# A change to a kernel

A Trainium2 kernel in raw Bass for eight cores. Each change is traced through the code before it is run; then its result is given, and at the end why.

## The inputs

From the reference program:

~~~python
kernel_name = 'mk_sandwich_d1_jaxref_2048_10ede5'
def setup_inputs(seed: int = 0):
    np.random.seed(seed)
    _w = jnp.asarray
    def _L0_attn_setup():
        import jax, jax.numpy as jnp
        import numpy as np
        EPS = 0.0001
        NEG_BIAS = 0.01
        key = jax.random.key(seed)
        ks = jax.random.split(key, 9)
        B, L, D_MODEL, HALF = (4, 4096, 2048, 32)
        return {'u': jax.random.normal(ks[0], (B, L, D_MODEL), dtype=jnp.float32), 'Lambda_unconstrained_re': jax.random.normal(ks[1], (HALF,), dtype=jnp.float32) * 0.1 - 1.0, 'Lambda_im': jax.random.normal(ks[2], (HALF,), dtype=jnp.float32) * 3.0, 'B_re': jax.random.normal(ks[3], (HALF, D_MODEL), dtype=jnp.float32) * 0.02, 'B_im': jax.random.normal(ks[4], (HALF, D_MODEL), dtype=jnp.float32) * 0.02, 'C_re': jax.random.normal(ks[5], (D_MODEL, HALF), dtype=jnp.float32) * 0.05, 'C_im': jax.random.normal(ks[6], (D_MODEL, HALF), dtype=jnp.float32) * 0.05, 'D': jax.random.normal(ks[7], (D_MODEL,), dtype=jnp.float32) * 0.1, 'log_Delta': jax.random.uniform(ks[8], (2 * HALF,), minval=-3.0, maxval=-1.0, dtype=jnp.float32)}
    _L0_attn_in = _L0_attn_setup()
    def _L0_ffn_setup():
        import jax, jax.numpy as jnp
        import numpy as np
        DIM = 2048
        HID = 5632
        ZERO_POINT = 128.0
        def _qlinear(x, wq, scale):
            W = (wq.astype(jnp.float32) - ZERO_POINT) * scale[:, None]
            return jnp.einsum('bsd,hd->bsh', x, W)
        key = jax.random.key(seed)
        ks = jax.random.split(key, 7)
        B, S = (4, 2048)
        sg = jax.random.uniform(ks[1], (HID,)) * (0.02 / np.sqrt(DIM)) + 0.0001
        su = jax.random.uniform(ks[3], (HID,)) * (0.02 / np.sqrt(DIM)) + 0.0001
        sd = jax.random.uniform(ks[5], (DIM,)) * (0.02 / np.sqrt(HID)) + 0.0001
        return {'x': jax.random.normal(ks[0], (B, S, DIM), dtype=jnp.float32), 'wq_gate': jax.random.randint(ks[2], (HID, DIM), 0, 256, dtype=jnp.int32), 's_gate': sg, 'wq_up': jax.random.randint(ks[4], (HID, DIM), 0, 256, dtype=jnp.int32), 's_up': su, 'wq_down': jax.random.randint(ks[6], (DIM, HID), 0, 256, dtype=jnp.int32), 's_down': sd}
    _L0_ffn_in = _L0_ffn_setup()
    _d = {
        "L0_attn_u": _L0_attn_in["u"],
        "L0_attn_Lambda_unconstrained_re": _L0_attn_in["Lambda_unconstrained_re"],
        "L0_attn_Lambda_im": _L0_attn_in["Lambda_im"],
        "L0_attn_B_re": _L0_attn_in["B_re"],
        "L0_attn_B_im": _L0_attn_in["B_im"],
        "L0_attn_C_re": _L0_attn_in["C_re"],
        "L0_attn_C_im": _L0_attn_in["C_im"],
        "L0_attn_D": _L0_attn_in["D"],
        "L0_attn_log_Delta": _L0_attn_in["log_Delta"],
        "L0_ffn_wq_gate": _L0_ffn_in["wq_gate"],
        "L0_ffn_s_gate": _L0_ffn_in["s_gate"],
        "L0_ffn_wq_up": _L0_ffn_in["wq_up"],
        "L0_ffn_s_up": _L0_ffn_in["s_up"],
        "L0_ffn_wq_down": _L0_ffn_in["wq_down"],
        "L0_ffn_s_down": _L0_ffn_in["s_down"],
    }
    _x0 = _d["L0_attn_u"]
    _d["L0_attn_u"] = jax.random.normal(jax.random.fold_in(jax.random.key(seed), 1), (4, 4096, 2048), dtype=_x0.dtype)
    del _x0
    return _d
~~~

## The kernel

This version passes the check below. Parts that the changes do not touch are left out, as marked.

~~~python
import contextlib
import numpy as np
import concourse.bass as bass
import concourse.mybir as mybir
from concourse.bass_utils import run_bass_kernel_spmd
# ... lines 6 to 12 stand in the diff
HID = 5632
NCH = 32
T = 2048
# ... lines 16 to 21 stand in the diff
NP = len(PASS)
NO = tuple(n // 128 for n in PASS)
OT = tuple(sum(NO[:i]) for i in range(NP))
BLK = 256
# ... lines 26 to 38 left out
def build_program():
    nc = bass.Bass("TRN2", target_bir_lowering=False)
    d_in = {}
    def din(name, shape, dt):
        d_in[name] = nc.dram_tensor(name, shape, dt, kind="ExternalInput").ap()
# ... lines 44 to 60 left out
    ARENA = 207 * KB
    arena = st.enter_context(nc.sbuf_tensor("arena", [128, ARENA], U8)).ap()
    def vf32(off_kb, n):
        off = int(off_kb * KB)
        assert off % 4 == 0 and off + 4 * n <= ARENA, (off_kb, n)
        return arena[:, off:off + 4 * n].bitcast(F32)
# ... lines 67 to 70 left out
    ubuf = [vf32(8 * i, 2048) for i in range(4)]
    t1buf = [vbf(32, 2048), vbf(36, 2048)]
    xnbuf = vbf(40, 2048)
# ... lines 74 to 88 left out
    rtab = vf32(97, 256)
    rmat = vf32(98, 128)
    id_f = vf32(98.5, 128)
    id_bf = vbf(99, 128)
    cols = vf32(99.25, 448)
    sdrep = vf32(101, 2048)
# ... lines 95 to 97 left out
    st4 = vf32(205, 96)
    sgbuf = vf32(205.5, HB)
    subuf = vf32(205.75, HB)
    wgb = [vbf(185, 2048), vbf(193, 2048), vbf(165, 2048), vbf(173, 2048)]
    wub = [vbf(189, 2048), vbf(197, 2048), vbf(169, 2048), vbf(177, 2048)]
# ... lines 103 to 109 stand in the diff
    tmp2 = vf32(130.75, 32)
    cosraw = vf32(131, 256)
    sinraw = vf32(132, 256)
    sinb = vf32(133, 256)
    ddiag = vbf(134, 2048)
    dcol = vf32(138, 16)
    def y4(p, ti):
        if ti < 2:
            return vf32((109 if p % 2 == 0 else 125) + 8 * ti, 2048)
        return vf32(60 + 8 * (ti - 2), 2048)
    def col(i, n=1):
        return cols[:, i:i + n]
    mv_a = [col(0, 2), col(2, 2)]
    sd_a = [col(4), col(5)]
    rs_a = [col(6), col(7)]
    nm_a = [col(8), col(9)]
    mv_y = [col(10, 2), col(12, 2)]
    sd_y = [col(14), col(15)]
    rs_y = [col(16), col(17)]
    mv_x = [col(18, 2), col(20, 2)]
    sd_x = [col(22), col(23)]
    rs_x = [col(24), col(25)]
    nm_x = [col(26), col(27)]
    shift = col(28, 16)
    mv4 = col(44, 8)
    sd4 = col(52, 4)
    rs4 = col(56, 4)
    nm4 = col(60, 4)
    bi4 = col(64, 4)
    st_a = col(68, 24)
    st_y = col(92, 24)
    st_x = col(116, 24)
    p3 = col(140, 3)
    c_lunc, c_lim, c_logd = col(140), col(141), col(142)
    c_delta, c_ab, c_e2, c_l1 = col(143), col(144), col(145), col(146)
    c_mx, c_sp, c_lamre, c_lnr = col(147), col(148), col(149), col(150)
    c_theta, c_r, c_are, c_aim = col(151), col(152), col(153), col(154)
    c_c1, c_l2, c_den, c_rden = col(155), col(156), col(157), col(158)
    c_p, c_q, c_dre, c_dim = col(159), col(160), col(161), col(162)
# ... lines 149 to 154 stand in the diff
          for i in range(8)]
    psb = [x.bitcast(BF16) for x in ps]
    def ffn_bank(p, m):
        return ps[(0, 1, 2)[m % 3] + (0 if p % 2 == 0 else 4)]
    def s5_base(q):
        return 4 if q % 2 == 1 or q == 0 else 0
    def tr_bank(q, h):
        return psb[s5_base(q) + h]
    def bu_bank(q):
        return ps[s5_base(q) + 2]
    def y_bank(q, k, qu):
# ... lines 166 to 173 stand in the diff
    def sem(name):
        return st.enter_context(nc.semaphore(name))
    p3_in, b_in, c_in, k_in, d_rep_in = (sem("p3_in"), sem("b_in"),
# ... lines 177 to 183 stand in the diff
    res_out = [sem(f"res_out{i}") for i in range(2)]
    wg_in = [sem(f"wg_in{i}") for i in range(4)]
    wu_in = [sem(f"wu_in{i}") for i in range(4)]
    wd_in = [sem(f"wd_in{i}") for i in range(4)]
    konst, signs, skip_ok = sem("konst"), sem("signs"), sem("skip_ok")
    coef, coef_a, coef_p = sem("coef"), sem("coef_a"), sem("coef_p")
    tabs_ok, phase_ok, sin_ok, tpd_ev = (
        sem("tabs_ok"), sem("phase_ok"), sem("sin_ok"), sem("tpd_ev"))
    a_st, a_mv, a_sd, a_rs, a_nm, a_app = (sem("a_st"), sem("a_mv"),
                                           sem("a_sd"), sem("a_rs"),
                                           sem("a_nm"), sem("a_app"))
    tp_mm, tp_ev, bu_mm, carry_mm = (sem("tp_mm"), sem("tp_ev"),
                                     sem("bu_mm"), sem("carry_mm"))
    rot_ok, carry_ok, scan_ok, cs_ok = (sem("rot_ok"), sem("carry_ok"),
                                        sem("scan_ok"), sem("cs_ok"))
    y_mm, y_ev, y_st, y_mv, y_sd, y_rs, y_sh = (
        sem("y_mm"), sem("y_ev"), sem("y_st"), sem("y_mv"), sem("y_sd"),
        sem("y_rs"), sem("y_sh"))
    x1_ok, x_st, x_mv, x_sd, x_rs, x_nm, xn_ok = (
        sem("x1_ok"), sem("x_st"), sem("x_mv"), sem("x_sd"), sem("x_rs"),
        sem("x_nm"), sem("xn_ok"))
    g_mm, u_mm, silu_ok, h_ok = (sem("g_mm"), sem("u_mm"), sem("silu_ok"),
                                 sem("h_ok"))
    wdz, s2_piece, s2_done, e_sc, e_st = (sem("wdz"), sem("s2_piece"),
                                          sem("s2_done"), sem("e_sc"),
                                          sem("e_st"))
    l4_mv, l4_sd, l4_rs, l4_nm, l4_bi, l4_app, res_ok = (
        sem("l4_mv"), sem("l4_sd"), sem("l4_rs"), sem("l4_nm"),
        sem("l4_bi"), sem("l4_app"), sem("res_ok"))
# ... lines 213 to 218 left out
    def front_of(k):
        return 4 * (k // 2) + 2 + k % 2
    def tile_buf(j):
        return row_tile(j) if own_tile(j) else 2 + j % 2
# ... lines 223 to 228 left out
    tj = {}
# ... lines 230 to 244 left out
    spill = {}
# ... lines 246 to 251 left out
    def wait_evac(eng, n, h):
        if n >= LEADJOBS:
            eng.wait_ge(tp_ev, LEADJOBS + 2 * (n - LEADJOBS) + h + 1)
        elif h == 0:
            eng.wait_ge(tp_ev, n + 1)
        else:
            eng.wait_ge(tpd_ev, n + 1)
# ... lines 259 to 268 left out
    def emit_sync(q_):
        def u_tile(q, j):
            fi = fi0(q) + j
            src = d_in["u"] if own_tile(j) else d_in["uprev"]
# ... lines 273 to 281 left out
        def x1_store(q, k):
            go = OT[q] + k
            q_.wait_ge(x1_ok, go + 1)
            q_.dma_start(x1_spill[go * 128:(go + 1) * 128, :],
                         ubuf[spill[go][0]][:, :]).then_inc(
                             x1_out[spill[go][0]], 16)
        def x1_load(p, ti):
            go = OT[p] + ti
            q_.wait_ge(x1_out[spill[go][0]], 16 * spill[go][1])
# ... lines 291 to 293 left out
        def store(p, ti):
            go = OT[p] + ti
            q_.wait_ge(res_ok, go + 1)
            q_.dma_start(out_hbm[go * 128:(go + 1) * 128, :],
                         x1t[ti % 2][:, :]).then_inc(res_out[ti % 2], 16)
        q_.dma_start(p3, d_in["p3"]).then_inc(p3_in, 16)
        q_.dma_start(dcol, d_in["dcol"]).then_inc(dcol_in, 16)
        for j in range(4):
            u_tile(0, j)
        q_.dma_start(sgbuf[:, :], d_in["sg"]).then_inc(k_in, 16)
        q_.dma_start(subuf[:, :], d_in["su"]).then_inc(k_in, 16)
# ... lines 305 to 308 left out
        q_.dma_start(sdrep[:, :], d_in["sd"]).then_inc(sd_in, 16)
        for p in range(NP):
            if p + 1 < NP:
                if p >= 1:
                    q_.wait_ge(s2_done, s2n(p - 1, 3, NO[p - 1] - 1))
                    for j in range(4):
                        u_tile(p + 1, j)
                else:
                    q_.wait_ge(xn_ok, OT[0] + NO[0])
                    for b in range(4):
                        if scnt_at(0, b):
                            q_.wait_ge(x1_out[b], 16 * scnt_at(0, b))
                    for j in range(4):
                        u_tile(1, j)
            if p >= 1:
                for ti in range(NO[p - 1]):
                    store(p - 1, ti)
                    if ti + 2 < NO[p - 1]:
                        go = OT[p - 1] + ti
                        q_.wait_ge(res_out[ti % 2],
# ... lines 329 to 335 left out
            if p + 1 < NP:
                q_.wait_ge(x1_ok, OT[p + 1] + NO[p + 1])
            else:
                q_.wait_ge(res_out[0], 16 * (OT[p] // 2))
                q_.wait_ge(res_out[1], 16 * (OT[p] // 2))
            x1_load(p, 0)
            x1_load(p, 1)
        for ti in range(NO[NP - 1]):
            store(NP - 1, ti)
            if ti + 2 < NO[NP - 1]:
                go = OT[NP - 1] + ti
                q_.wait_ge(res_out[ti % 2], 16 * (go // 2 + 1))
                x1_load(NP - 1, ti + 2)
        q_.wait_ge(res_out[0], 16 * 8)
        q_.wait_ge(res_out[1], 16 * 8)
        for b in range(4):
            q_.wait_ge(x1_out[b], 16 * scnt[b])
    def scnt_at(q, b):
        return sum(1 for go, (bb, n) in spill.items()
                   if bb == b and go < OT[q] + NO[q])
# ... lines 356 to 362 stand in the diff
        mul(c_aim, c_r, sinraw[:, 0:1])
        g.wait_ge(coef_p, 2)
        g.tensor_scalar(c_c1, c_are, -1.0, None, ALU.add).then_inc(coef_p, 1)
# ... lines 366 to 371 left out
        g.tensor_tensor(c_q, c_c1l, c_p, ALU.add).then_inc(coef_p, 1)
        g.tensor_tensor(c_dimn, c_p2, c_q2, ALU.subtract).then_inc(coef_p, 1)
# ... lines 374 to 383 left out
        g.tensor_tensor(c_a, c_ta, c_tb, ALU.subtract).then_inc(coef_p, 1)
        g.tensor_tensor(c_b, c_tc, c_td, ALU.add).then_inc(coef_p, 1)
        g.wait_ge(coef_p, 17)
        g.tensor_scalar(tab4[:, :], cosraw[:, :], c_a, None,
                        ALU.mult).then_inc(coef_p, 1)
        g.tensor_scalar(sinb[:, :], sinraw[:, :], c_b, None,
                        ALU.mult).then_inc(coef_p, 1)
# ... lines 391 to 400 left out
        g.tensor_scalar(rmat[:, 0:64], t64[:, :], cosraw[:, BLK - 1:BLK],
                        None, ALU.mult).then_inc(coef_p, 1)
        g.tensor_scalar(tmp[:, :], t64[:, 32:64], c_nsl, None,
                        ALU.mult).then_inc(coef_p, 1)
        g.tensor_scalar(tmp2[:, :], t64[:, 0:32], sinraw[:, BLK - 1:BLK],
                        None, ALU.mult).then_inc(coef_p, 1)
        g.wait_ge(coef_p, 24)
        g.tensor_tensor(rmat[:, 0:32], rmat[:, 0:32], tmp[:, :],
                        ALU.add).then_inc(tabs_ok, 1)
        g.tensor_tensor(rmat[:, 32:64], rmat[:, 32:64], tmp2[:, :],
                        ALU.add).then_inc(tabs_ok, 1)
        g.tensor_scalar(costab[:, :], cosraw[:, :], c_s1, None,
                        ALU.mult).then_inc(tabs_ok, 1)
        g.tensor_scalar(sintab[:, :], sinraw[:, :], -2.0, None,
                        ALU.mult).then_inc(tabs_ok, 1)
    def emit_gpsimd(g):
        g.memset(id_f[:, :], 1.0).then_inc(konst, 1)
        g.memset(id_bf[:, :], 1.0).then_inc(konst, 1)
        g.wait_ge(konst, 2)
        g.affine_select(id_f[:, :], id_f[:, :], pattern=[[-1, 128]],
                        compare_op=ALU.is_equal, fill=0.0, base=0,
                        channel_multiplier=1).then_inc(konst, 1)
        g.affine_select(id_bf[:, :], id_bf[:, :], pattern=[[-1, 128]],
                        compare_op=ALU.is_equal, fill=0.0, base=0,
                        channel_multiplier=1).then_inc(konst, 1)
        g.iota(iot[:, :], pattern=[[1, BLK]], base=1, channel_multiplier=0,
               allow_small_or_imprecise_dtypes=True).then_inc(konst, 1)
        g.memset(c_eps, EPS_LN).then_inc(konst, 1)
# ... lines 429 to 440 stand in the diff
                wg_in[b], 16)
        def up_weights(p, hb):
            b, n = wuse[p, hb]
# ... lines 444 to 448 left out
        def skip_term(go):
            q = max(i for i in range(NP) if OT[i] <= go)
            k = go - OT[q]
            fi = fi0(q) + front_of(k)
            g.wait_ge(a_app, fi + 1)
            if go == OT[1]:
                g.wait_ge(d_rep_in, 16)
            if k >= 2:
                g.wait_ge(x1_ok, go - 1)
# ... lines 458 to 460 left out
            elif q == 1:
                g.wait_ge(x1_ok, OT[0] + NO[0])
            g.tensor_tensor(ybuf[k % 2][:, :], t1buf[fi % 2][:, :],
                            drep[:, :], ALU.mult).then_inc(skip_ok, 1)
        def down_piece(p, dg, r):
# ... lines 466 to 472 stand in the diff
        g.dma_start(w1[:, :], d_in["ca"]).then_inc(c_in, 16)
        g.dma_start(w2[:, :], d_in["cb"]).then_inc(c_in, 16)
        for hb in range(RING[0]):
            weights(0, hb)
        g.dma_start(drep[:, :], d_in["drep"]).then_inc(d_rep_in, 16)
        for p in range(NP):
            for hb in range(HB):
# ... lines 480 to 491 left out
                for r in range(len(WD0_ISSUE[p])):
                    if hb != WD0_ISSUE[p][r]:
                        continue
                    if r == 0:
                        g.wait_ge(tp_mm, 2 * jobs_through(p + 1))
                        g.wait_ge(xn_ok, OT[p + 1] + NO[p + 1])
# ... lines 498 to 517 left out
    def emit_scalar(s_):
# ... lines 519 to 522 left out
        s_.activation(c_e2, c_ab, AF.Exp, scale=-1.0).then_inc(coef_a, 1)
        s_.wait_ge(coef_a, 3)
        s_.activation(c_l1, c_e2, AF.Ln, bias=1.0).then_inc(coef_a, 1)
        s_.wait_ge(coef, 4)
# ... lines 527 to 533 stand in the diff
            if fi >= 2:
                s_.wait_ge(a_rs, fi - 1)
            s_.activation(sd_a[fi % 2], mv_a[fi % 2][:, 1:2], AF.Sqrt,
                          bias=c_eps).then_inc(a_sd, 1)
        def apply_a(q, j):
            fi = fi0(q) + j
            s_.wait_ge(a_nm, fi + 1)
            if fi >= 2:
# ... lines 542 to 547 stand in the diff
                s_.wait_ge(s2_done, s2n(q - 2, 3, NO[q - 2] - 1))
            s_.activation(t1buf[fi % 2][:, :], ubuf[tile_buf(j)][:, :],
                          AF.Identity, scale=rs_a[fi % 2],
                          bias=nm_a[fi % 2]).then_inc(a_app, 1)
        def evac_a(q, j):
            fi = fi0(q) + j
            n = tj["a", fi]
            blk = fi // 2
            if blk >= 2:
                s_.wait_ge(bu_mm, blk - 1)
            if q == 1 and j == 2:
                s_.wait_ge(y_mm, 4 * NO[0])
            if q >= 2 and j < 4:
                s_.wait_ge(res_ok, OT[q - 2] + NO[q - 2])
            for h in range(2 if q else 1):
                s_.wait_ge(tp_mm, 2 * n + h + 1)
                s_.activation(
# ... lines 565 to 571 stand in the diff
            if k == 0 and q >= 2:
                s_.wait_ge(res_ok, OT[q - 2] + NO[q - 2])
            for h in range(2 if q else 1):
                s_.wait_ge(tp_mm, 2 * n + h + 1)
                s_.activation(
# ... lines 577 to 583 stand in the diff
            if go >= 2:
                s_.wait_ge(y_rs, go - 1)
# ... lines 586 to 592 stand in the diff
                          bias=c_eps).then_inc(x_sd, 1)
        def apply_x(go):
            s_.wait_ge(x_nm, go + 1)
            if go >= 1:
                s_.wait_ge(tp_mm, 2 * tj["x", go - 1] + 2)
# ... lines 598 to 603 stand in the diff
                for j in range(2 * no):
                    if s == fr[j] + 1:
                        sqrt_a(fi0(q) + j)
                for k in range(no):
                    if s == bk[k] + 3:
                        root_y(OT[q] + k)
                    if s == bk[k] + 6:
                        root_x(OT[q] + k)
                for j in range(2 * no):
                    if s == fr[j] + 2:
                        apply_a(q, j)
                for k in range(no):
                    if s == bk[k] + 7:
                        apply_x(OT[q] + k)
# ... lines 618 to 624 left out
        def l4_root(p):
            s_.wait_ge(l4_mv, OT[p] + NO[p])
            s_.activation(sd4[:, 0:NO[p]],
                          mv4.rearrange("p (t c) -> p t c", c=2)[
                              :, 0:NO[p], 1],
                          AF.Sqrt, bias=c_eps).then_inc(l4_sd, 1)
        def l4_apply(p, ti):
            s_.wait_ge(l4_bi, p + 1)
            s_.activation(y4(p, ti)[:, :], y4(p, ti)[:, :], AF.Identity,
                          scale=rs4[:, ti:ti + 1],
                          bias=bi4[:, ti:ti + 1]).then_inc(l4_app, 1)
        sqrt_a(0)
        apply_a(0, 0)
        sqrt_a(1)
# ... lines 639 to 657 stand in the diff
            for hb in range(HB):
                n = p * HB + hb
                if p + 1 < NP:
# ... lines 661 to 664 left out
                s_.activation(h2[hb % 2][:, 0:PASS[p]],
                              ffn_bank(p, 2 * hb)[:, 0:PASS[p]], AF.Silu,
                              scale=sgbuf[:, hb:hb + 1]).then_inc(silu_ok, 1)
# ... lines 668 to 677 left out
            l4_apply(NP - 1, ti)
    def emit_tensor(t):
        t.wait_ge(konst, 4)
# ... lines 681 to 696 stand in the diff
        def bu_product(q, b):
            blk = blk0(q) + b
            if blk == 0:
                t.wait_ge(b_in, 16)
            wait_evac(t, tj["a", 2 * blk + 1], 0)
            wait_evac(t, tj["a", 2 * blk + 1], 1)
# ... lines 703 to 705 left out
            for kt in range(16):
                mm = t.matmul(bu_bank(q)[:, 0:BLK],
                              bt[:, kt * 128:(kt + 1) * 128],
                              t1T[blk % 2][:, kt * BLK:(kt + 1) * BLK],
                              start=(kt == 0), stop=(kt == 15))
                if kt == 15:
                    mm.then_inc(bu_mm, 1)
        def carry(q, b):
            blk = blk0(q) + b
            if blk == 0:
                t.wait_ge(tabs_ok, 6)
            t.wait_ge(scan_ok, blk + 1)
            t.matmul(bu_bank(q)[:, 511:512], rmat[:, :],
                     zst[:, BLK - 1:BLK], start=True,
                     stop=True).then_inc(carry_mm, 1)
        def y_quarter(q, k, qu):
# ... lines 722 to 728 left out
            if q == 1 and n == 0:
                t.wait_ge(x1_ok, NO[0])
# ... lines 731 to 734 left out
            t.matmul(y_bank(q, k, qu), cz[own % 2][:, tk], w1[:, dq],
                     start=(q >= 1), stop=False)
            t.matmul(y_bank(q, k, qu), sz[own % 2][:, tk], w2[:, dq],
                     start=False, stop=True).then_inc(y_mm, 1)
        def skip_products(k):
# ... lines 740 to 749 stand in the diff
                                kt * BLK + k * 128 + 128],
                         ddiag[:, kt * 128:(kt + 1) * 128],
                         start=(kt % 4 == 0), stop=False)
        def insert(q, s, half):
# ... lines 754 to 756 left out
            if half == 0:
                for b in range(no):
                    if s == bu[b] + 2:
                        carry(q, b)
                for j in range(2 * no):
                    if s == fr[j] + 3:
                        transposes(q, tj["a", fi0(q) + j],
                                   t1buf[(fi0(q) + j) % 2], a_app,
                                   fi0(q) + j + 1)
                for k in range(no):
                    if s == bk[k] + 8:
                        transposes(q, tj["x", OT[q] + k], xnbuf, xn_ok,
# ... lines 769 to 773 left out
            else:
                for b in range(no):
                    if s == bu[b]:
                        bu_product(q, b)
                for k in range(no):
                    if s == bk[k] - 1:
# ... lines 780 to 792 stand in the diff
            y_quarter(0, 0, qu)
        skip_products(1)
# ... lines 795 to 802 stand in the diff
            wait_evac(t, jobs_through(p) - 1, 1)
            for hb in range(HB):
                n = p * HB + hb
# ... lines 806 to 811 left out
                for kt in range(16):
                    mm = t.matmul(ffn_bank(p, 2 * hb)[:, 0:n_tok],
                                  wgb[b][:, kt * 128:(kt + 1) * 128],
                                  xnt[p % 2][:, kt * n_tok:(kt + 1) * n_tok],
# ... lines 816 to 862 left out
    def emit_vector(v):
# ... lines 864 to 872 left out
        v.tensor_scalar(c_mx, c_lunc, 0.0, None, ALU.max).then_inc(coef, 1)
        v.wait_ge(coef_a, 4)
        v.wait_ge(coef, 1)
        v.tensor_tensor(c_sp, c_mx, c_l1, ALU.add).then_inc(coef, 1)
        v.wait_ge(coef, 2)
        v.tensor_scalar(c_lamre, c_sp, 0.0101, -1.0, ALU.add,
                        ALU.mult).then_inc(coef, 1)
        v.wait_ge(coef, 3)
        v.tensor_tensor(c_lnr, c_lamre, c_delta, ALU.mult).then_inc(coef, 1)
        v.tensor_tensor(c_theta, c_lim, c_delta, ALU.mult).then_inc(coef, 1)
        v.wait_ge(konst, 9)
        v.wait_ge(coef, 5)
# ... lines 885 to 922 stand in the diff
            v.tensor_copy(dst, bank.rearrange(
# ... lines 924 to 934 stand in the diff
            v.wait_ge(u_in[b], 16 * n)
            if fi >= 1:
                v.wait_ge(a_mv, fi)
            if fi >= 2:
                v.wait_ge(a_nm, fi - 1)
            for c in range(4):
# ... lines 941 to 946 stand in the diff
            fi = fi0(q) + j
            v.wait_ge(a_sd, fi + 1)
            if fi >= 2:
                v.wait_ge(a_app, fi - 1)
            v.reciprocal(rs_a[fi % 2], sd_a[fi % 2]).then_inc(a_rs, 1)
            v.wait_ge(a_rs, fi + 1)
            v.scalar_tensor_tensor(nm_a[fi % 2], mv_a[fi % 2][:, 0:1], -1.0,
                                   rs_a[fi % 2], ALU.mult,
                                   ALU.mult).then_inc(a_nm, 1)
        def scan(q, b):
            blk = blk0(q) + b
            v.wait_ge(bu_mm, blk + 1)
            if blk == 0:
                v.wait_ge(tabs_ok, 6)
            else:
                v.wait_ge(scan_ok, blk)
            v.tensor_tensor(prod[:, :], bu_bank(q)[:, 0:BLK], tab4[:, :],
                            ALU.mult).then_inc(rot_ok, 1)
            if blk >= 1:
                v.wait_ge(carry_ok, blk)
            v.wait_ge(rot_ok, blk + 1)
            if blk >= 1 and own_before(blk) >= 1:
                v.wait_ge(cs_ok, 2 * own_before(blk))
            v.tensor_tensor_scan(zst[:, :], rtab[:, :], prod[:, :], zinit,
                                 ALU.mult, ALU.add).then_inc(scan_ok, 1)
            if b % 2 == 1:
                v.wait_ge(scan_ok, blk + 1)
                go = OT[q] + 2 * (b // 2)
                i = (go // 2) % 2
                if go >= 4:
                    v.wait_ge(y_mm, 4 * (go - 2))
                v.tensor_tensor(cz[i][:, :], costab[:, :], zst[:, :],
                                ALU.mult).then_inc(cs_ok, 1)
                v.tensor_tensor(sz[i][:, :], sintab[:, :], zst[:, :],
                                ALU.mult).then_inc(cs_ok, 1)
# ... lines 982 to 1003 left out
        def stats_y(q, k):
# ... lines 1005 to 1011 left out
            if go >= 2:
                v.wait_ge(y_sh, go - 1)
            for c in range(4):
                src = (y_bank(0, k, c) if q == 0
                       else ybuf[k % 2][:, 512 * c:512 * c + 512])
                v.bn_stats(st_y[:, 6 * c:6 * c + 6], src).then_inc(y_st, 1)
            v.wait_ge(y_st, 4 * (go + 1))
            v.bn_aggr(mv_y[go % 2], st_y[:, :]).then_inc(y_mv, 1)
        def norm_y(q, k):
            go = OT[q] + k
            v.wait_ge(y_sd, go + 1)
            if go >= 2:
                v.wait_ge(x1_ok, go - 1)
            v.reciprocal(rs_y[go % 2], sd_y[go % 2]).then_inc(y_rs, 1)
            v.wait_ge(y_rs, go + 1)
            v.scalar_tensor_tensor(shift[:, go:go + 1], mv_y[go % 2][:, 0:1],
                                   -1.0, rs_y[go % 2], ALU.mult,
                                   ALU.mult).then_inc(y_sh, 1)
        def residual(q, k):
            go = OT[q] + k
# ... lines 1032 to 1061 stand in the diff
            v.wait_ge(x_sd, go + 1)
            if go >= 2:
                v.wait_ge(xn_ok, go - 1)
            v.reciprocal(rs_x[go % 2], sd_x[go % 2]).then_inc(x_rs, 1)
            v.wait_ge(x_rs, go + 1)
            v.scalar_tensor_tensor(nm_x[go % 2], mv_x[go % 2][:, 0:1], -1.0,
                                   rs_x[go % 2], ALU.mult,
                                   ALU.mult).then_inc(x_nm, 1)
# ... lines 1070 to 1113 left out
        def down_evac(p, dg, ti):
# ... lines 1115 to 1123 left out
            v.tensor_tensor(dst, s2_bank_ap(p, dg, ti),
                            sdrep[:, c * 512:(c + 1) * 512],
                            ALU.mult).then_inc(e_sc, 1)
# ... lines 1127 to 1136 left out
        def l4_norm(p):
# ... lines 1138 to 1140 left out
            v.reciprocal(rs4[:, 0:n], sd4[:, 0:n]).then_inc(l4_rs, 1)
            v.wait_ge(l4_rs, p + 1)
            v.scalar_tensor_tensor(nm4[:, 0:n], mean, -1.0, rs4[:, 0:n],
                                   ALU.mult, ALU.mult).then_inc(l4_nm, 1)
            v.wait_ge(l4_nm, p + 1)
            v.tensor_tensor(bi4[:, 0:n], nm4[:, 0:n],
                            shift[:, OT[p]:OT[p] + n],
                            ALU.add).then_inc(l4_bi, 1)
        def result(p, ti):
            go = OT[p] + ti
            v.wait_ge(l4_app, go + 1)
            v.wait_ge(x1_in[ti % 2], 16 * (go // 2 + 1))
            v.tensor_tensor(x1t[ti % 2][:, :], y4(p, ti)[:, :],
# ... lines 1154 to 1169 stand in the diff
        carry_copy(0, 1)
# ... lines 1171 to 1184 stand in the diff
            for hb in range(HB):
                if hb >= 1:
                    hidden(p, hb - 1)
# ... lines 1188 to 1247 left out
def kernel(L0_attn_u, L0_attn_Lambda_unconstrained_re, L0_attn_Lambda_im,
# ... lines 1249 to 1263 left out
    dcol = np.ascontiguousarray(
# ... lines 1265 to 1297 left out
~~~

## The check

Each version is built for the chip and then run in the instruction-level simulator with its race detector on. The run must end, and the outputs must be finite and agree with the reference within bounds. A version can fail by a data race, a semaphore race, a deadlock, NaN or inf, wrong values, a read of memory that it has not written, or a refusal by the build. The simulator fills memory that was never written with NaN and refuses most reads of bytes that still belong to an earlier tile. The race detector takes semaphore waits and drains, with what follows from them, as order. Queue order serves between TensorE's matmuls and transposes, except in the row-tile case below; on another engine it does not order a compute instruction's write after an earlier compute instruction's read, whatever the distance. It also counts as data races, when nothing orders them, two engines on one PSUM bank and 32-partition quadrant, reads included; two matmuls from different row tiles of one tiling mode into one bank and quadrant; and two Pool instructions in which different Q7 cores both read or both write the same 16 partitions, the cores being counted from each operand's start partition. A wait on an engine's compute instruction covers its earlier compute instructions. Most reads of SBUF or PSUM bytes last written under another tensor's name are refused, padding included.

## Change 1, to the kernel above

~~~diff
--- before.py
+++ after.py
@@ -6,7 +6,6 @@
 F32 = mybir.dt.float32
 BF16 = mybir.dt.bfloat16
 U8 = mybir.dt.uint8
-I32 = mybir.dt.int32
 AF = mybir.ActivationFunctionType
 ALU = mybir.AluOpType
 B, L, D = 4, 4096, 2048
@@ -16,6 +15,7 @@
 HB = 44
 PI = float(np.pi)
 TWO_PI = float(2.0 * np.pi)
+ROUND = float(1.5 * 2 ** 23)
 EPS_LN = 1e-5
 KB = 1024
 PASS = (256, 512, 512, 512, 256)
@@ -103,7 +103,6 @@
     ph_p = vf32(125, 256)
     ph_q = vf32(126, 256)
     ph_r = vf32(127, 256)
-    ph_i = arena[:, 128 * KB:129 * KB].bitcast(I32)
     iot = vf32(129, 256)
     t64 = vf32(130, 64)
     tmp = vf32(130.5, 32)
@@ -149,6 +148,10 @@
     c_sdim, c_nsl, c_p2, c_q2 = col(163), col(164), col(165), col(166)
     c_eps, c_s1, c_m1, c_m2 = col(167), col(169), col(170), col(171)
     zinit = col(172)
+    ssq = [col(188, 4), col(192, 4)]
+    ssum = [col(196), col(197)]
+    nmx = [col(198), col(199)]
+    sqout = vf32(139.5, 512)
     c_dimn, c_c1l, c_ta, c_tb = col(173), col(174), col(175), col(176)
     c_tc, c_td, c_a, c_b = col(177), col(178), col(179), col(180)
     ps = [st.enter_context(nc.psum_tensor(f"ps{i}", [128, 512], F32)).ap()
@@ -166,8 +169,12 @@
         if q == 0:
             return ps[4 * k + qu]
         return ps[s5_base(q) + 3] if qu % 2 == 0 else ps[7 - s5_base(q)]
-    def xt_bank(q, h):
-        return psb[h] if q == 0 else tr_bank(q, h)
+    def lt_bank(j, h):
+        return psb[(4 + h) if j % 2 == 0 else (7, 3)[h]]
+    def xt_bank(k, h):
+        return psb[2 * k + h]
+    def lead_xn(k):
+        return xnbuf if k == 0 else t1buf[0]
     def s2_bank_ap(p, dg, ti):
         first = 4 if p % 2 == 0 else 0
         return ps[(first if dg % 2 == 0 else 4 - first) + ti]
@@ -177,7 +184,9 @@
                                          sem("c_in"), sem("k_in"),
                                          sem("d_rep_in"))
     sd_in, dcol_in, diag_ok = sem("sd_in"), sem("dcol_in"), sem("diag_ok")
-    y_hd = sem("y_hd")
+    y_hd, xn_dve, x_mean, x_sq, x_sum = (
+        sem("y_hd"), sem("xn_dve"), sem("x_mean"), sem("x_sq"),
+        sem("x_sum"))
     u_in = [sem(f"u_in{i}") for i in range(4)]
     x1_out = [sem(f"x1_out{i}") for i in range(4)]
     x1_in = [sem(f"x1_in{i}") for i in range(2)]
@@ -356,7 +365,7 @@
     def coefficients(g):
         def mul(out, a, b):
             g.tensor_tensor(out, a, b, ALU.mult).then_inc(coef_p, 1)
-        g.wait_ge(coef, 16)
+        g.wait_ge(coef, 13)
         g.wait_ge(coef_a, 5)
         g.wait_ge(sin_ok, 2)
         mul(c_are, c_r, cosraw[:, 0:1])
@@ -429,12 +438,6 @@
         g.memset(rmat[:, :], 0.0).then_inc(konst, 1)
         g.memset(rtab[:, :], 1.0).then_inc(konst, 1)
         g.memset(zinit, 0.0).then_inc(konst, 1)
-        g.wait_ge(konst, 4)
-        g.wait_ge(dcol_in, 16)
-        for kt in range(16):
-            g.tensor_scalar(ddiag[:, kt * 128:(kt + 1) * 128], id_bf[:, :],
-                            dcol[:, kt:kt + 1], None,
-                            ALU.mult).then_inc(diag_ok, 1)
         def gate_weights(p, hb):
             b, n = wuse[p, hb]
             g.dma_start(wgb[b][:, :], d_in["wg"][hb, :, :]).then_inc(
@@ -466,7 +469,7 @@
             g.dma_start(wdp[r][:, :],
                         d_in["wd"][DGS[p][dg], :, 5632 * r:5632 * (r + 1)]).then_inc(
                             wd_in[r], 16)
-        g.wait_ge(u_in[0], 16)
+        g.wait_ge(u_in[3], 16)
         g.dma_start(bt[:, :], d_in["bt"]).then_inc(b_in, 16)
         coefficients(g)
         g.wait_ge(u_in[1], 16)
@@ -527,7 +530,7 @@
         s_.activation(c_r, c_lnr, AF.Exp).then_inc(coef_a, 1)
         s_.wait_ge(phase_ok, 1)
         s_.activation(sinraw[:, :], ph_p[:, :], AF.Sin).then_inc(sin_ok, 1)
-        s_.wait_ge(phase_ok, 3)
+        s_.wait_ge(phase_ok, 2)
         s_.activation(cosraw[:, :], ph_r[:, :], AF.Sin).then_inc(sin_ok, 1)
         def sqrt_a(fi):
             s_.wait_ge(a_mv, fi + 1)
@@ -542,6 +545,8 @@
                 s_.wait_ge(tp_mm, 2 * tj["a", fi - 2] + 2)
                 qq, jj = (q, j - 2) if j >= 2 else (q - 1,
                                                    2 * NO[q - 1] - 2 + j)
+                if fi == 4:
+                    s_.wait_ge(tp_mm, 2 * tj["x", 1] + 2)
                 if own_tile(jj) and qq >= 1:
                     s_.wait_ge(skip_ok, OT[qq] + row_tile(jj) + 1 - NO[0])
             if j < 2 and q >= 2:
@@ -565,7 +570,8 @@
                     t1T[blk % 2].rearrange("p (k t) -> p k t", k=16)[
                         :, 8 * h:8 * h + 8, (fi % 2) * 128:
                         (fi % 2) * 128 + 128],
-                    tr_bank(q, h).rearrange("p (k t) -> p k t", k=8),
+                    (tr_bank(q, h) if q else lt_bank(j, h)).rearrange(
+                        "p (k t) -> p k t", k=8),
                     AF.Copy).then_inc(tp_ev, 1)
         def evac_x(q, k):
             n = tj["x", OT[q] + k]
@@ -577,7 +583,8 @@
                     xnt[q % 2][:, 0:16 * PASS[q]].rearrange(
                         "p (k t) -> p k t", k=16)[
                         :, 8 * h:8 * h + 8, k * 128:k * 128 + 128],
-                    xt_bank(q, h).rearrange("p (k t) -> p k t", k=8),
+                    (tr_bank(q, h) if q else xt_bank(k, h)).rearrange(
+                        "p (k t) -> p k t", k=8),
                     AF.Copy).then_inc(tp_ev, 1)
         def root_y(go):
             s_.wait_ge(y_mv, go + 1)
@@ -586,7 +593,7 @@
             s_.activation(sd_y[go % 2], mv_y[go % 2][:, 1:2], AF.Sqrt,
                           bias=c_eps).then_inc(y_sd, 1)
         def root_x(go):
-            s_.wait_ge(x_mv, go + 1)
+            s_.wait_ge(x_mv, go + 1 - NO[0])
             if go >= 2:
                 s_.wait_ge(x_rs, go - 1)
             s_.activation(sd_x[go % 2], mv_x[go % 2][:, 1:2], AF.Sqrt,
@@ -598,6 +605,30 @@
             s_.activation(xnbuf[:, :], ubuf[spill[go][0]][:, :],
                           AF.Identity, scale=rs_x[go % 2],
                           bias=nm_x[go % 2]).then_inc(xn_ok, 1)
+        def square_x(k, c):
+            s_.wait_ge(x_mean, k + 1)
+            if c < 3:
+                s_.wait_ge(y_hd, 3 * k + c + 1)
+            else:
+                s_.wait_ge(x1_ok, k + 1)
+            if 4 * k + c >= 1:
+                s_.wait_ge(x_sq, 4 * k + c)
+            s_.activation(sqout[:, :],
+                          ubuf[spill[k][0]][:, 512 * c:512 * c + 512],
+                          AF.Square, bias=nmx[k],
+                          accum_out=ssq[k][:, c:c + 1]).then_inc(x_sq, 1)
+        def lead_root_x(k):
+            s_.wait_ge(x_sq, 4 * (k + 1))
+            s_.activation(ssq[k], ssq[k], AF.Identity,
+                          accum_out=ssum[k]).then_inc(x_sum, 1)
+            s_.wait_ge(x_sum, k + 1)
+            s_.activation(sd_x[k], ssum[k], AF.Sqrt, bias=c_eps,
+                          scale=1.0 / D).then_inc(x_sd, 1)
+        def lead_apply_x(k):
+            s_.wait_ge(x_nm, k + 1)
+            s_.activation(lead_xn(k)[:, 0:1024],
+                          ubuf[spill[k][0]][:, 0:1024], AF.Identity,
+                          scale=rs_x[k], bias=nm_x[k]).then_inc(xn_ok, 1)
         def step(q, s, late):
             no, fr, bk = NO[q], FRONT[NO[q]], BACK[NO[q]]
             if not late:
@@ -639,19 +670,24 @@
         apply_a(0, 1)
         evac_a(0, 0)
         sqrt_a(2)
+        evac_a(0, 1)
         apply_a(0, 2)
-        evac_a(0, 1)
         sqrt_a(3)
-        apply_a(0, 3)
         evac_a(0, 2)
         evac_a(0, 3)
         root_y(0)
         root_y(1)
-        root_x(0)
-        apply_x(0)
+        for c in range(4):
+            square_x(0, c)
+        lead_root_x(0)
+        square_x(1, 0)
+        square_x(1, 1)
+        lead_apply_x(0)
+        square_x(1, 2)
+        square_x(1, 3)
+        lead_root_x(1)
         evac_x(0, 0)
-        root_x(1)
-        apply_x(1)
+        lead_apply_x(1)
         evac_x(0, 1)
         s_.wait_ge(k_in, 32)
         for p in range(NP):
@@ -681,16 +717,45 @@
         def free_s5_banks(q):
             if q >= 2:
                 t.wait_ge(e_st, s2n(q - 2, 3, NO[q - 2] - 1))
-        def transposes(q, n, src, ready, count, bank=tr_bank):
+        def transposes(q, n, src, ready, count):
             t.wait_ge(ready, count)
             for h in range(2):
                 if n >= 1:
                     wait_evac(t, n - 1, h)
                 for kk in range(8):
                     kt = 8 * h + kk
-                    tr = t.transpose(bank(q, h)[:, kk * 128:
+                    tr = t.transpose(tr_bank(q, h)[:, kk * 128:
                                                    (kk + 1) * 128],
                                      src[:, kt * 128:(kt + 1) * 128],
+                                     id_bf[:, :])
+                    if kk == 7:
+                        tr.then_inc(tp_mm, 1)
+        def lead_transposes_a(j):
+            t.wait_ge(a_app, j + 1)
+            for h in range(2):
+                if j >= 2:
+                    wait_evac(t, j - 2, h)
+                for kk in range(8):
+                    kt = 8 * h + kk
+                    tr = t.transpose(lt_bank(j, h)[:, kk * 128:
+                                                   (kk + 1) * 128],
+                                     t1buf[j % 2][:, kt * 128:
+                                                  (kt + 1) * 128],
+                                     id_bf[:, :])
+                    if kk == 7:
+                        tr.then_inc(tp_mm, 1)
+        def lead_transposes_x(k):
+            for h in range(2):
+                if h == 0:
+                    t.wait_ge(xn_ok, k + 1)
+                else:
+                    t.wait_ge(xn_dve, k + 1)
+                for kk in range(8):
+                    kt = 8 * h + kk
+                    tr = t.transpose(xt_bank(k, h)[:, kk * 128:
+                                                   (kk + 1) * 128],
+                                     lead_xn(k)[:, kt * 128:
+                                                (kt + 1) * 128],
                                      id_bf[:, :])
                     if kk == 7:
                         tr.then_inc(tp_mm, 1)
@@ -740,10 +805,12 @@
             wait_evac(t, tj["a", 2 + k], 0)
             wait_evac(t, tj["a", 2 + k], 1)
             if k == 0:
-                t.wait_ge(diag_ok, 16)
+                t.wait_ge(diag_ok, 1)
             else:
                 t.wait_ge(carry_ok, 2)
             for kt in range(16):
+                if k == 0 and kt == 12:
+                    wait_evac(t, tj["a", 3], 1)
                 t.matmul(y_bank(0, k, kt // 4)[:, (kt % 4) * 128:
                                                (kt % 4 + 1) * 128],
                          t1T[1][:, kt * BLK + k * 128:
@@ -780,13 +847,13 @@
                         y_quarter(q, k, 1)
                     if s == bk[k]:
                         y_quarter(q, k, 3)
-        transposes(0, 0, t1buf[0], a_app, 1)
-        transposes(0, 1, t1buf[1], a_app, 2)
+        lead_transposes_a(0)
+        lead_transposes_a(1)
         bu_product(0, 0)
-        transposes(0, 2, t1buf[0], a_app, 3)
-        transposes(0, 3, t1buf[1], a_app, 4)
+        lead_transposes_a(2)
+        lead_transposes_a(3)
+        carry(0, 0)
         skip_products(0)
-        carry(0, 0)
         bu_product(0, 1)
         carry(0, 1)
         for qu in range(4):
@@ -795,8 +862,8 @@
         for qu in range(4):
             y_quarter(0, 1, qu)
         t.wait_ge(x1_ok, 1)
-        for k in range(NO[0]):
-            transposes(0, tj["x", k], xnbuf, xn_ok, k + 1, xt_bank)
+        lead_transposes_x(0)
+        lead_transposes_x(1)
         for p in range(NP):
             n_tok = PASS[p]
             wait_evac(t, jobs_through(p) - 1, 0)
@@ -885,38 +952,28 @@
         v.tensor_scalar(ph_p[:, :], iot[:, :], c_theta, None,
                         ALU.mult).then_inc(coef, 1)
         v.wait_ge(coef, 6)
-        v.tensor_scalar(ph_q[:, :], ph_p[:, :], 1.0 / TWO_PI, None,
+        v.tensor_scalar(ph_q[:, :], ph_p[:, :], 1.0 / TWO_PI, ROUND,
+                        ALU.mult, ALU.add).then_inc(coef, 1)
+        v.wait_ge(coef, 7)
+        v.tensor_scalar(ph_r[:, :], ph_q[:, :], -ROUND, -TWO_PI, ALU.add,
                         ALU.mult).then_inc(coef, 1)
-        v.wait_ge(coef, 7)
-        v.tensor_copy(ph_i, ph_q[:, :]).then_inc(coef, 1)
         v.wait_ge(coef, 8)
-        v.tensor_copy(ph_r[:, :], ph_i).then_inc(coef, 1)
+        v.tensor_tensor(ph_q[:, :], ph_r[:, :], ph_p[:, :],
+                        ALU.add).then_inc(coef, 1)
         v.wait_ge(coef, 9)
-        v.scalar_tensor_tensor(ph_p[:, :], ph_r[:, :], -TWO_PI, ph_p[:, :],
-                               ALU.mult, ALU.add).then_inc(coef, 1)
-        v.wait_ge(coef, 10)
-        v.tensor_scalar(ph_r[:, :], ph_p[:, :], PI, None,
-                        ALU.is_gt).then_inc(coef, 1)
-        v.wait_ge(coef, 11)
-        v.scalar_tensor_tensor(ph_p[:, :], ph_r[:, :], -TWO_PI, ph_p[:, :],
-                               ALU.mult, ALU.add).then_inc(coef, 1)
-        v.wait_ge(coef, 12)
-        v.tensor_scalar(ph_r[:, :], ph_p[:, :], -PI, None,
-                        ALU.is_lt).then_inc(coef, 1)
-        v.wait_ge(coef, 13)
-        v.scalar_tensor_tensor(ph_p[:, :], ph_r[:, :], TWO_PI, ph_p[:, :],
-                               ALU.mult, ALU.add).then_inc(phase_ok, 1)
+        v.tensor_scalar(ph_p[:, :], ph_q[:, :], PI, -PI, ALU.min,
+                        ALU.max).then_inc(phase_ok, 1)
         v.wait_ge(phase_ok, 1)
         v.scalar_tensor_tensor(ph_q[:, :], ph_p[:, :], -1.0, ph_p[:, :],
-                               ALU.mult, ALU.max).then_inc(phase_ok, 1)
-        v.wait_ge(phase_ok, 2)
+                               ALU.mult, ALU.max).then_inc(coef, 1)
+        v.wait_ge(coef, 10)
         v.tensor_scalar(ph_r[:, :], ph_q[:, :], -1.0, PI / 2.0, ALU.mult,
                         ALU.add).then_inc(phase_ok, 1)
         v.tensor_tensor(c_l2, c_lamre, c_lamre, ALU.mult).then_inc(coef, 1)
-        v.wait_ge(coef, 14)
+        v.wait_ge(coef, 11)
         v.scalar_tensor_tensor(c_den, c_lim, c_lim, c_l2, ALU.mult,
                                ALU.add).then_inc(coef, 1)
-        v.wait_ge(coef, 15)
+        v.wait_ge(coef, 12)
         v.reciprocal(c_rden, c_den).then_inc(coef, 1)
         def evac_half(n, dst, bank):
             v.wait_ge(tp_mm, 2 * n + 2)
@@ -924,11 +981,11 @@
                 "p (k t) -> p k t", k=8)).then_inc(tpd_ev, 1)
         def evac_half_a(j):
             evac_half(j, t1T[j // 2].rearrange("p (k t) -> p k t", k=16)[
-                :, 8:16, (j % 2) * 128:(j % 2) * 128 + 128], tr_bank(0, 1))
+                :, 8:16, (j % 2) * 128:(j % 2) * 128 + 128], lt_bank(j, 1))
         def evac_half_x(k):
             evac_half(tj["x", k], xnt[0][:, 0:16 * PASS[0]].rearrange(
                 "p (k t) -> p k t", k=16)[:, 8:16, k * 128:k * 128 + 128],
-                xt_bank(0, 1))
+                xt_bank(k, 1))
         def stats_a(q, j):
             fi = fi0(q) + j
             b, n = uuse[fi]
@@ -941,6 +998,8 @@
                 v.bn_stats(st_a[:, 6 * c:6 * c + 6],
                            ubuf[b][:, 512 * c:512 * c + 512]).then_inc(
                                a_st, 1)
+                if c == 1 and q == 0 and j >= 1:
+                    norm_a(0, j - 1)
             v.wait_ge(a_st, 4 * (fi + 1))
             v.bn_aggr(mv_a[fi % 2], st_a[:, :]).then_inc(a_mv, 1)
         def norm_a(q, j):
@@ -1032,30 +1091,59 @@
             ub = ubuf[spill[go][0]]
             v.wait_ge(y_rs, go + 1)
             v.wait_ge(a_app, fi0(q) + front_of(k) + 1)
-            if q == 0:
-                for c in range(4):
-                    uc = ub[:, 512 * c:512 * c + 512]
-                    v.scalar_tensor_tensor(
-                        uc, y_bank(0, k, c), rs_y[go % 2], uc, ALU.mult,
-                        ALU.add).then_inc(y_hd if c < 3 else x1_ok, 1)
-                return
             v.scalar_tensor_tensor(ub[:, :], ybuf[k % 2][:, :],
                                    rs_y[go % 2], ub[:, :], ALU.mult,
                                    ALU.add).then_inc(x1_ok, 1)
+        def diagonal():
+            v.wait_ge(konst, 4)
+            v.wait_ge(dcol_in, 16)
+            v.tensor_tensor(
+                ddiag.rearrange("p (k t) -> p k t", k=16),
+                id_bf.unsqueeze(1).to_broadcast([128, 16, 128]),
+                dcol.unsqueeze(2).to_broadcast([128, 16, 128]),
+                ALU.mult).then_inc(diag_ok, 1)
+        def lead_apply_a(j):
+            v.wait_ge(a_nm, j + 1)
+            v.wait_ge(a_app, j)
+            v.wait_ge(tp_mm, 2 * (j - 2) + 2)
+            v.tensor_scalar(t1buf[j % 2][:, :], ubuf[tile_buf(j)][:, :],
+                            rs_a[j % 2], nm_a[j % 2], ALU.mult,
+                            ALU.add).then_inc(a_app, 1)
+        def lead_residual(k, c):
+            ub = ubuf[spill[k][0]]
+            v.wait_ge(y_rs, k + 1)
+            v.wait_ge(a_app, front_of(k) + 1)
+            uc = ub[:, 512 * c:512 * c + 512]
+            v.scalar_tensor_tensor(
+                uc, y_bank(0, k, c), rs_y[k], uc, ALU.mult,
+                ALU.add).then_inc(y_hd if c < 3 else x1_ok, 1)
+        def lead_mean_x(k):
+            v.wait_ge(y_sh, k + 1)
+            v.tensor_tensor(nmx[k], shift[:, k:k + 1], mv_a[k][:, 0:1],
+                            ALU.subtract).then_inc(x_mean, 1)
+        def lead_norm_x(k):
+            v.wait_ge(x_sd, k + 1)
+            v.reciprocal(rs_x[k], sd_x[k]).then_inc(x_rs, 1)
+            v.wait_ge(x_rs, k + 1)
+            v.tensor_tensor(nm_x[k], nmx[k], rs_x[k],
+                            ALU.mult).then_inc(x_nm, 1)
+        def lead_apply_x(k):
+            v.wait_ge(x_nm, k + 1)
+            v.tensor_scalar(lead_xn(k)[:, 1024:2048],
+                            ubuf[spill[k][0]][:, 1024:2048], rs_x[k],
+                            nm_x[k], ALU.mult, ALU.add).then_inc(xn_dve, 1)
         def stats_x(q, k):
             go = OT[q] + k
             ub = ubuf[spill[go][0]]
             v.wait_ge(x1_ok, go + 1)
-            if q == 0:
-                v.wait_ge(y_hd, 3 * (go + 1))
-            if go >= 1:
-                v.wait_ge(x_mv, go)
+            if go > NO[0]:
+                v.wait_ge(x_mv, go - NO[0])
             if go >= 2:
                 v.wait_ge(x_nm, go - 1)
             for c in range(4):
                 v.bn_stats(st_x[:, 6 * c:6 * c + 6],
                            ub[:, 512 * c:512 * c + 512]).then_inc(x_st, 1)
-            v.wait_ge(x_st, 4 * (go + 1))
+            v.wait_ge(x_st, 4 * (go + 1 - NO[0]))
             v.bn_aggr(mv_x[go % 2], st_x[:, :]).then_inc(x_mv, 1)
         def norm_x(q, k):
             go = OT[q] + k
@@ -1154,16 +1242,15 @@
                             x1t[ti % 2][:, :], ALU.add).then_inc(res_ok, 1)
         stats_a(0, 0)
         stats_a(0, 1)
-        norm_a(0, 0)
+        diagonal()
         stats_a(0, 2)
-        norm_a(0, 1)
         evac_half_a(0)
         stats_a(0, 3)
-        norm_a(0, 2)
         evac_half_a(1)
         norm_a(0, 3)
+        lead_apply_a(3)
+        scan(0, 0)
         evac_half_a(2)
-        scan(0, 0)
         evac_half_a(3)
         carry_copy(0, 0)
         scan(0, 1)
@@ -1171,14 +1258,20 @@
         stats_y(0, 0)
         stats_y(0, 1)
         norm_y(0, 0)
-        residual(0, 0)
+        lead_mean_x(0)
+        for c in range(4):
+            lead_residual(0, c)
         norm_y(0, 1)
-        stats_x(0, 0)
-        residual(0, 1)
-        norm_x(0, 0)
-        stats_x(0, 1)
+        lead_mean_x(1)
+        lead_residual(1, 0)
+        lead_residual(1, 1)
+        lead_norm_x(0)
+        lead_apply_x(0)
+        lead_residual(1, 2)
+        lead_residual(1, 3)
         evac_half_x(0)
-        norm_x(0, 1)
+        lead_norm_x(1)
+        lead_apply_x(1)
         evac_half_x(1)
         v.wait_ge(k_in, 32)
         for p in range(NP):
~~~

### Trace

1. The diff, hunk by hunk.
- Constants: `I32` and `ph_i` go, `ROUND` arrives.
- Columns: `ssq` (188..195), `ssum` (196, 197), `nmx` (198, 199), and `sqout` at 139.5 KiB for 512 fp32.
- Banks: `lt_bank(j, h)` gives 4, 5 for even j and 7, 3 for odd j; `xt_bank(k, h)` gives 2k+h; `lead_xn(1)` is `t1buf[0]`.
- Semaphores: `xn_dve`, `x_mean`, `x_sq`, `x_sum`.
- Pool: `coef` 16 becomes 13, the ddiag loop goes with its `konst` and `dcol_in` waits, and `u_in[0]` becomes `u_in[3]`.
- Scalar: `phase_ok` 3 becomes 2; an extra wait at fi == 4; `root_x` counts from `NO[0]`; new squares, root and half apply; new lead order.
- Tensor: lead transposes, `carry(0, 0)` before `skip_products(0)`, `diag_ok` 1, an extra wait at kt == 12.
- Vector: a new phase chain, `diagonal`, `lead_apply_a`, chunked residuals, means, a half apply, new lead order.
- The sync queue has no hunk.

2. Phase chain counts. `coef` reaches 5 at c_theta, then ph_p 6, ph_q 7, ph_r 8, the sum 9, the absolute value 10, c_l2 11, c_den 12, c_rden 13. Pool waits for 13, and `phase_ok` gets exactly two increments. Every overwrite of ph_q, ph_r or ph_p follows a wait on its last reader. Adding 1.5·2^23 rounds to an integer in fp32, and the clamp bounds the argument to ±π. The counts agree.

3. Does Pool lose an order with `g.wait_ge(konst, 4)`? It still waits for `coef` 13, and Vector passes `v.wait_ge(konst, 9)` before `coef` 6. All nine setup instructions are therefore covered. `diagonal` carries its own waits on `konst` 4 and `dcol_in` 16.

4. Columns. The printed allocations end at col(180), plus col(28..43) and the statistics at 68..139, so 188..199 are fresh. `sqout` covers 139.5 to 141.5 KiB, clear of ddiag (134..138) and dcol. It meets `y4` of an odd pass, which is written only from that later pass on. Other tenants of 141 KiB are in lines left out, so nothing is concluded there.

5. Lead deadlock test. `stats_a(0, 1)` calls `norm_a(0, 0)`, which needs `a_sd` 1 from `sqrt_a(0)`; that needs `a_mv` 1, already issued. `norm_a(0, 2)` inside `stats_a(0, 3)` needs `a_sd` 3; `sqrt_a(2)` follows `apply_a(0, 1)` (a_nm 2) and `evac_a(0, 0)` (tp_mm 1), both reachable. `norm_a(0, 3)` needs `a_sd` 4, after `apply_a(0, 2)` with a_nm 3. `lead_apply_a(3)` waits for a_app 3 and tp_mm 4, then raises a_app to 4, so transposes of tile 3 can run before `scan(0, 0)` and the moved carry. The chain ends.

6. Banks in the lead. Tile 2 goes into banks 4, 5 after evacuation of tile 0, and tile 3 into 7, 3 after tile 1. `skip_products(0)` writes banks 0..3; bank 3 is still read by Vector for tile 3, and `if k == 0 and kt == 12: wait_evac(t, tj["a", 3], 1)` holds exactly the matmuls of bank 3. Bank 6 holds `bu`. `skip_products(1)` on banks 4..7 waits for tile 3's evacuations and `carry_ok` 2. The x transposes into banks 0..3 follow `t.wait_ge(x1_ok, 1)`, after the last Vector read of `y_bank(0, 0, c)`.

7. Mean and variance. `shift` is −mean(y)·rs and `mv_a[k]` last held fi = 2+k, so `nmx` = shift − mean(u) is minus the mean of the stored row. Squares summed over four chunks and scaled by 1/D give the variance. `nm_x = nmx * rs_x` matches. `square_x(1, 1)` needs y_hd 5, and `lead_residual(1, 1)` precedes `lead_norm_x(0)`, so no wait loops. `x_mv` and `x_st` are consistently offset by two tiles.

8. `t1buf[0]` as xn of tile 1: its next writer, `apply_a` at fi == 4, waits for `2 * tj["x", 1] + 2` = 12 on tp_mm. Tensor's x1 reads are complete by then.

9. What does `xn_ok` now mean? Before, one increment covered the whole read of `ubuf[spill[go][0]]`. Now Scalar's `lead_apply_x` reads columns 0..1023 and increments `xn_ok`, while Vector's reads 1024..2047 and increments `xn_dve`. Only Tensor is printed waiting on `xn_dve`. The remaining waiter on the old meaning is the sync queue: `q_.wait_ge(xn_ok, OT[0] + NO[0])`, that is 2, then the `x1_out` waits, then `u_tile(1, j)` for j = 0..3.

10. Buffers by hand. `tile_buf(j)` is `row_tile(j)` for own tiles, else 2 + j % 2; own tiles are j = 2, 3 by `front_of`. The four loads therefore take buffers 2, 3, 0, 1, and `u_tile(1, 3)` refills buffer 1, which Vector's `lead_apply_x(1)` reads.

11. Is tile 0 still covered? Vector's `lead_apply_x(0)` precedes `lead_norm_x(1)`, whose `x_nm` 2 Scalar awaits before its second `xn_ok`. Buffer 0 is safe.

12. Is tile 1 covered? Vector's `lead_apply_x(1)` starts after the same `x_nm` 2, alongside Scalar's. Scalar's `xn_ok` 2 carries nothing from that Vector instruction: its previous wait, in `evac_x(0, 0)`, is tp_mm 9. The `x1_out` waits cover stores that depend on `x1_ok` 2, earlier than the apply. So the DMA write of buffer 1, columns 1024..2047, has no printed order after Vector's read. The rest of `u_tile` (lines 273 to 281) is left out; the explicit `xn_ok` wait ahead of its four calls shows where the release was placed.

13. Timing probably lets Vector finish first. The detector, however, counts only semaphore order, so a fast finish does not close it. Values would most likely stay right.

14. Other same-engine reuse: `rs_x[0]` is rewritten at go = 2, after `evac_half_x(1)` waited for tp_mm 12, itself behind `xn_dve` 2. That one is ordered.

15. Weighing: the phase counts, banks and waits close. The single open place is the refill of `ubuf[1]` released by `xn_ok` alone while Vector's half of the apply is signalled on `xn_dve`. It is unordered on every schedule the printed lines allow, so the forecast is a data race between the pass-1 load and Vector's read; a wait hidden in `u_tile` is the remaining way to a pass.

Verdict before the run: it fails with a data race (chance of passing: 23 in 100).

### Result

The version failed with a data race.

~~~text
RaceCondition: Single-core race (core 0)
WRITE(arena) without proper synchronization with prior op READ(arena) which is DVE instruction #100, but this WRITE is only synchronized with DVE instructions through #99. The current op is SDMA packets on HWDGE queue of SP (qSPDynamicHW) engines 0,1,2,3,4,5,6,7,8,9,10,11,12,13,14,15 (#14 on engine 0).
Prior Instruction I-2856 : DVE TensorScalarPtr out=[dt.bfloat16@arena_set+17408:[[105984, 128], [1, 1024]]] in=[dt.float32@arena_set+3072:[[52992, 128], [1, 1024]], dt.float32@arena_set+25433:[[52992, 128], [1, 1]], dt.float32@arena_set+25435:[[52992, 128], [1, 1]]] op0=AluOpType.mult reverse0=False op1=AluOpType.add reverse1=False apply_transpose=False is_tensor_scalar_addr=False is_scalar_tensor_tensor=False is_tensor_tensor_scan=False negate_second_output=False  update:S[xn_dve]++1
Current Instruction I-65 :  SP DMACopy out=[dt.float32@arena_set+2048:[[52992, 128], [1, 2048]]] in=[dt.float32@u_set+786432:[[2048, 128], [1, 2048]]] queue=qSPDynamicHW mode=Copy oob_is_err=True cce_op=AluOpType.bypass single_packet=False ant_dge_precooked=True  update:S[u_in1]+=16
~~~

## Trying a fix

Steps 9, 10 and 12 found it. Prior read I-2856, DVE #100 at arena_set+3072, is `lead_apply_x(1)` on `ubuf[1]`, signalling `xn_dve`; current write I-65 at +2048, signalling `u_in1`, is `u_tile(1, 3)`. Sync waits only for `xn_ok`; it also needs `xn_dve` 2.

~~~diff
--- before.py
+++ after.py
@@ -325,4 +325,5 @@
                 else:
                     q_.wait_ge(xn_ok, OT[0] + NO[0])
+                    q_.wait_ge(xn_dve, NO[0])
                     for b in range(4):
                         if scnt_at(0, b):
~~~

`xn_dve` gets exactly two increments, so a wait for 2 covers both Vector half reads before any of the four pass-1 loads. Neither half apply depends on those loads, so the wait should not close a loop. The reused columns and `t1buf[0]` are ordered through tp_mm 12. What remains is a second fault hidden behind this one, perhaps in the left-out tenants of `sqout` or in the tolerances. Chance of passing: 87 in 100.

The patched version passed the check.

The run confirms that the added wait orders all four pass-1 loads after both Vector halves, and that no left-out line turns it into a loop; the patched version was not run on a chip. The patch cures the fault. The loads into buffers 2, 3 and 0 are also held until Vector's half of tile 1's apply has finished, which those buffers do not require. No other printed waiter needs the same line.

## Why change 1 failed

The deciding rule, from the check's text and the message, is that a wait on an engine's compute instruction covers that engine's earlier compute instructions and what that engine had itself waited for, and nothing that another engine does alongside. Before the change one Scalar `apply_x` read the whole row, so `xn_ok` 2 covered the read of every column.

On a chip the order is missing too, since engines synchronize only through semaphores. Vector would likely finish first; not run.

The trace in hindsight. The forecast was right, by the reported cause. Steps 9, 10 and 12 decided it, and they hold.

Step 9's "The remaining waiter on the old meaning is the sync queue" is false: `norm_x` also has `v.wait_ge(xn_ok, go - 1)`, 1 at go = 2 and 2 at go = 3. Step 13's "counts only semaphore order" is false: drains count too, and queue order between TensorE's matmuls and transposes, except in the row-tile case.

The result settles the doubt about lines left out in `u_tile`: no wait there covered this read. Steps 8 and 12 took 12 and 9 from job numbers in lines left out. The bytes at 141 KiB in step 4 stayed unchecked in print, but the patched version passes.

To carry over. When a read that one engine did is split over two engines with separate semaphores, list every waiter that used the old semaphore to free the source buffer or another operand of the read, DMA queues included, and check that each is ordered after both halves, by a wait of its own or through another one.
